# A change to a kernel

A Trainium2 kernel in raw Bass. Each change is traced through the code before it is run; then its result is given, and at the end why.

## The inputs

From the reference program:

~~~python
kernel_name = 'mk_gnn_resnorm_d1_gnn_r8_ed59f7'
~~~

The reference program's inputs, by name, type and shape:

~~~text
x: float32 [6250, 128]
src: int32 [200000]
dst: int32 [200000]
edge_attr_20: float32 [200000, 20]
edge_weight: float32 [200000]
L0_gnn_W_in2f: float32 [128, 128]
L0_gnn_W_filt1: float32 [20, 128]
L0_gnn_b_filt1: float32 [128]
L0_gnn_W_filt2: float32 [128, 128]
L0_gnn_b_filt2: float32 [128]
L0_gnn_W_out1: float32 [128, 128]
L0_gnn_b_out1: float32 [128]
L0_gnn_W_out2: float32 [128, 128]
L0_gnn_b_out2: float32 [128]
~~~

## The kernel

This version passes the check below. Parts that the changes do not touch are left out, as marked.

~~~python
import math
from contextlib import ExitStack
import concourse.bass as bass
import numpy as np
from concourse import mybir
from concourse.alu_op_type import AluOpType as ALU
P = 128
NODES, DIM, RBF = 6250, 128, 20
EDGES = 200000
TILES = 4
GROUP = TILES * P
GROUPS = -(-EDGES // GROUP)
QUAD = 4
UNIT = 24
ROUTED_AT = (3, 6, 10, 13, 17, 20, 23)
PER_UNIT = len(ROUTED_AT)
# ... lines 17 to 19 left out
UNITS = -(-GROUPS // UNIT)
SLOTS = UNITS * UNIT
# ... lines 22 to 27 left out
HALF = UNIT // 2
ROUTES = PER_UNIT * (UNITS - 1)
TABLES = 4
PER_QUAD = QUAD * TILES
PAIRS = (GROUPS + 1) // 2
STRIPS = 2
STRIP = P // STRIPS
SLOT_TILES = 7
BUCKETS = STRIPS * SLOT_TILES
BUCKET = 448
SLOT_ROWS = SLOT_TILES * P
MOVING = 3 * DIM + 2
RING = SLOT_TILES
ROW = DIM + 1
CHUNK = 4 * P
FULL_CHUNKS = NODES // CHUNK
NODE_ROWS = -(-NODES // P) * P
TABLE_ROWS = NODE_ROWS + P
WINDOW_ROWS = TABLE_ROWS
LAST_H = WINDOW_ROWS - FULL_CHUNKS * CHUNK
# ... lines 48 to 50 left out
ROUND = 1.5 * 2.0 ** 23
BAND = 32
WEIGHT_COL = HALF * TILES
WINDOW_COL = 2 * HALF * TILES
SLOT_COL = WINDOW_COL + HALF
COLS = SLOT_COL + 4 * TILES
# ... lines 57 to 73 stand in the diff
ACT = mybir.ActivationFunctionType
AX_X = mybir.AxisListType.X
# ... lines 76 to 94 left out
def is_at(g, n):
    return isinstance(g[0], int) and g[1] == n
# ... lines 97 to 156 left out
    before = sum(taken((0, n), y) is not None for n in range(m[1]) for y in range(RING))
# ... lines 158 to 164 left out
def chunk_number(c):
    return 2 * c[0] + c[1]
def after_chunk(c):
    return 2 * c[0] + (c[1] + 1)
def landed_chunk(c):
    return 16 * c[0] + 16 * (c[1] // 2 + 1)
# ... lines 171 to 176 left out
def build(nc, t):
    with ExitStack() as ctx:
        def sb(name, shape, dt):
            return ctx.enter_context(nc.sbuf_tensor(name, shape, dt))
        def sem(name):
            return ctx.enter_context(nc.semaphore(name))
# ... lines 183 to 188 left out
        h_parts = dram("h_parts", (WINDOW_ROWS, 3 * DIM), BF16)
# ... lines 190 to 192 left out
        def at(offset, name, shape, dt):
            return nc.alloc_sbuf_tensor_at(name, shape, dt, offset=arena + offset)
# ... lines 195 to 202 left out
        minus_ln2 = sb("minus_ln2", [P, P], F32)
        ones_bias = sb("ones_bias", [P, P], BF16)
        w_in = sb("w_in", [P, DIM], F32)
        w_f1 = sb("w_f1", [P, DIM], F32)
        w_f2 = sb("w_f2", [P, DIM], F32)
        w_o1 = sb("w_o1", [P, DIM], F32)
        w_o2 = sb("w_o2", [P, DIM], F32)
# ... lines 210 to 214 left out
        edge_cols = sb("edge_cols", [P, 2 * UNITS, COLS], F32)
# ... lines 216 to 233 left out
        x_rows_at = -(-nc.sbuf_base // 32) * 32
        sb("x_rows_space", [P, NODE_ROWS // P * DIM + 8], F32)
        x_rows = nc.alloc_sbuf_tensor_at("x_rows", [P, NODE_ROWS // P * DIM], F32, offset=x_rows_at)
        stats = sb("stats", [P, 2, 4, 6], F32)
        mean_var = sb("mean_var", [P, 2, 4, 2], F32)
# ... lines 239 to 245 stand in the diff
        rank_max = sb("rank_max", [P, 1], F32)
        crowded = sb("crowded", [P, 1], F32)
        crowd = sb("crowd", [1, 1], F32)
        local_parts = sb("local_parts", [P, ROUTES, TILES, 2], BF16)
        slot_node = sb("slot_node", [P, RING, SLOT_TILES], F32)
        src_i = at(0, "src_i", [P, SLOTS * TILES], I32)
        weight_c = at(6528, "weight_c", [P, SLOTS * TILES], F32)
        dst_g = at(13056, "dst_g", [QUADS, QUAD, GROUP], I32)
# ... lines 254 to 272 stand in the diff
        moving = at(51296, "moving", [P, TILES, MOVING], BF16)
        message_r = at(54400, "message_r", [P, TILES, DIM], F32)
        rest_r = at(56448, "rest_r", [P, TILES, DIM], F32)
        h_rows = at(0, "h_rows", [P, 2, TILES, 3, DIM], BF16)
        h_sum = at(6144, "h_sum", [P, 2, GROUP], F32)
# ... lines 278 to 285 left out
        zeros = nc.alloc_sbuf_tensor_at("zeros", [P, TABLE_ROWS // (FIFTHS * P) * DIM], F32, offset=x_rows_at)
        pre_psum = ctx.enter_context(nc.psum_tensor("pre_psum", [P, 2, GROUP], F32))
        both_psum = ctx.enter_context(nc.psum_tensor("both_psum", [P, 2, GROUP], F32))
        unit_psum = ctx.enter_context(nc.psum_tensor("unit_psum", [P, 2, GROUP], F32))
        total_psum = ctx.enter_context(nc.psum_tensor("total_psum", [P, 2, GROUP], F32))
# ... lines 291 to 297 stand in the diff
        dve_step = sem("dve_step")
# ... lines 299 to 307 stand in the diff
        dst_i_loaded = [sem(f"dst_i_loaded{b}") for b in range(2)]
        window_loaded = [sem(f"window_loaded{i}") for i in range(QUAD)]
# ... lines 310 to 315 left out
        table_added = [sem(f"table_added{k}") for k in range(TABLES)]
        rows_gathered = [sem(f"rows_gathered{b}") for b in range(2)]
        h_sum_step, pool_turns = sem("h_sum_step"), sem("pool_turns")
        x_rows_loaded = sem("x_rows_loaded")
        parts_loaded = [sem(f"parts_loaded{b}") for b in range(2)]
        e_half, e_agg_t, e_agg_sb = sem("e_half"), sem("e_agg_t"), sem("e_agg_sb")
        e_pre, e_clamp, e_exp, e_ln, e_hidden = (sem(n) for n in ("e_pre", "e_clamp", "e_exp", "e_ln", "e_hidden"))
# ... lines 323 to 329 stand in the diff
        ring_done, node_done, hot_done = sem("ring_done"), sem("node_done"), sem("hot_done")
        taken_done, acc_done = sem("taken_done"), sem("acc_done")
        filter_psum, gather_psum = both_psum[:, 0, :], both_psum[:, 1, :]
        block = ctx.enter_context(nc.Block())
        def run_groups(eng, step):
# ... lines 335 to 339 left out
            for i in range(LAST_UNIT, GROUPS + 4):
                step((0, i))
        def run_units(eng, unit, rest):
            for u in range(-1, PEELED):
                unit((0, u * UNIT))
# ... lines 345 to 357 stand in the diff
            with eng.Fori(0, CHUNK_PAIRS) as j:
                step((j, CHUNK_FILL))
                step((j, CHUNK_FILL + 1))
            for i in range(CHUNK_FILL + 2 * CHUNK_PAIRS, CHUNKS + 3):
                step((0, i))
# ... lines 363 to 368 stand in the diff
                eng.wait_ge(s, through(g0, kind))
        def rows_landed(eng, g, kind):
            g0 = last_before(g, kind, QUAD)
            if g0 is not None:
                for k in range(TABLES):
# ... lines 374 to 399 stand in the diff
                         ).then_inc(spans_stored, 16)
            sp.wait_ge(dst16_made, 1)
            sp.dma_start(dst16.rearrange("(p e) -> p e", p=QUADS), dst_g16[:, :]).then_inc(edges16_stored, 16)
            sp.wait_ge(src16_made, 1)
            sp.dma_start(src16.rearrange("(p e) -> p e", p=QUADS), src_g16[:, :]).then_inc(edges16_stored, 16)
            sp.wait_ge(spans_stored, 32)
            sp.dma_start(base_all[:, :], base_d.partition_broadcast(P)).then_inc(spans_loaded, 16)
            sp.dma_start(spread_row[:, :], spread_d.partition_broadcast(1)).then_inc(spans_loaded, 16)
            def load_features(quad):
                b = quad[1] % 2
                if not isinstance(quad[0], int) or quad[1] >= 2:
                    sp.wait_ge(pre_done, through_pair((quad[0], 2 * quad[1] - 3)))
                sp.dma_start(f_t[:, b, :], t["f_t"][bass.ds(quad_number(quad) * P, P), :]).then_inc(f_loaded[b], 16)
            def load_dst(g):
                i = g[1] % QUAD
                done_with(sp, pick_done, g, every, QUAD)
                sp.dma_start(dst_b[:, i, :], dst16[bass.ds(number(g) * GROUP, GROUP)].partition_broadcast(P)
                             ).then_inc(dst_b_loaded[i], 16)
            def load_src(g, kind):
                i = g[1] % QUAD
                done_with(sp, same_done, g, kind, QUAD)
# ... lines 421 to 441 stand in the diff
                i = g[1] % QUAD
                start = sp.value_load(base_row[0:1, bass.ds(number(g), 1)], min_val=0, max_val=3 * (NODES - 1))
                done_with(sp, gather_done, g, every, QUAD)
                sp.dma_start(window[:, i, :],
                             h_parts.rearrange("n (k d) -> (n k) d", k=3)[bass.ds(start, P), :]
                             ).then_inc(window_loaded[i], 16)
            def load_dst_rows(quad):
                b = quad[1] % 2
                if not isinstance(quad[0], int) or quad[1] >= 2:
                    for k in range(2):
                        sp.wait_ge(rows_gathered[k], 128 * (UNIT // QUAD) * quad[0] + 128 * (quad[1] - 1))
                sp.dma_start(dst_i[:, b, :], t["dst_cols"][:, bass.ds(quad_number(quad) * PER_QUAD, PER_QUAD)]
# ... lines 454 to 460 stand in the diff
                sp.dma_start(x_rows[:, full // P * DIM:NODE_ROWS // P * DIM], t["x"][full:NODE_ROWS, :]
                             ).then_inc(x_rows_loaded, 16)
# ... lines 463 to 470 stand in the diff
                if not isinstance(g[0], int) or g[1] >= QUAD:
                    load_dst(g)
                load_window(g)
                if plain(g[1]) and (not isinstance(g[0], int) or g[1] >= QUAD):
# ... lines 475 to 504 left out
            def load_tables(c):
                b, tiles = c[1] % 2, tiles_of(c)
# ... lines 507 to 517 left out
        def _(pool):
# ... lines 519 to 526 left out
            pool.iota(row_id[:, :], pattern=[[0, 1]], base=0, channel_multiplier=1,
                      allow_small_or_imprecise_dtypes=True).then_inc(consts_made, 1)
            pool.iota(spare_row[:, :], pattern=[[0, 1]], base=NODE_ROWS, channel_multiplier=1,
                      allow_small_or_imprecise_dtypes=True).then_inc(consts_made, 1)
            pool.iota(order_bits[:, :], pattern=[[0, 1]], base=63 + 127, channel_multiplier=-1
                      ).then_inc(consts_made, 1)
            pool.wait_ge(const_step, 2)
            pool.affine_select(out=earlier[:, :], in_=earlier[:, :], compare_op=ALU.is_ge, fill=0.0, base=-1,
                               pattern=[[1, P]], channel_multiplier=-1).then_inc(consts_made, 1)
            pool.affine_select(out=ident[:, :], in_=ident[:, :], compare_op=ALU.not_equal, fill=1.0, base=0,
# ... lines 537 to 546 stand in the diff
            def scatter(g, kind):
# ... lines 548 to 558 stand in the diff
                        pool.sem_inc(pool_turns, 1)
                    pool.indirect_dma_start(tables[table], bass.IndirectOffsetOnAxis(index[:, i, k:k + 1], 0),
                                            total[:, i, k, 0:DIM], None, compute_op=ALU.add
                                            ).then_inc(table_added[table], 16)
            def gather(g):
                i, quad = g[1] % QUAD, (g[0], g[1] // QUAD)
                pool.wait_ge(dst_i_loaded[quad[1] % 2], quad_landed(quad))
                done_with(pool, h_dst_done, g, every, 2)
                pool.sem_inc(pool_turns, 1)
# ... lines 568 to 580 left out
            with pool.If(is_narrow):
                run_groups(pool, step_narrow)
# ... lines 583 to 590 stand in the diff
                if is_chunk(c):
                    b, n = c[1] % 2, tiles_of(c) * DIM
                    pool.wait_ge(parts_loaded[b], 16 * TABLES * c[0] + 16 * TABLES * (c[1] // 2 + 1))
                    previous(pool, e_agg_t, c, after_chunk)
                    pool.tensor_tensor(half_sum[:, b, 0:n], parts[:, b, 0, 0:n], parts[:, b, 1, 0:n],
                                       ALU.add).then_inc(e_half, 1)
            run_last_layers(pool, last_layers)
        @block.scalar
        def _(act):
            for dest, name in ((w_in, "w_in"), (w_f2, "w_f2"), (w_o2, "w_o2")):
                act.dma_start(dest[:, :], t[name]).then_inc(consts_loaded, 16)
            for dest, name in ((b_f2, "b_f2"), (b_o2, "b_o2")):
                act.dma_start(dest[:, :], t[name].partition_broadcast(P)).then_inc(consts_loaded, 16)
# ... lines 604 to 632 stand in the diff
            is_narrow = act.value_load(narrow[0:1, 0:1], min_val=0, max_val=1)
# ... lines 634 to 674 left out
            def weigh_h_dst(g, kind):
# ... lines 676 to 684 left out
                for k in range(TILES):
# ... lines 686 to 688 left out
                    last = act.activation(h_dst[:, b, d], source, ACT.Copy,
# ... lines 690 to 906 left out
            def last_layers(i):
# ... lines 908 to 923 left out
                if is_chunk(c):
                    b, tiles = c[1] % 2, tiles_of(c)
# ... lines 926 to 934 left out
            for b in range(2):
                act.wait_ge(out_stored[b], landed_chunk((0, CHUNKS - 1 - (CHUNKS - 1 - b) % 2)))
        @block.vector
        def _(dve):
            dve.wait_ge(dst_loaded, 16)
            dve.tensor_reduce(dst_low[:, :], dst_g[:, :, :], AX_X, ALU.min).then_inc(spans_made, 1)
            dve.tensor_reduce(dst_high[:, :], dst_g[:, :, :], AX_X, ALU.max).then_inc(dve_step, 1)
            dve.wait_ge(spans_made, 1)
# ... lines 943 to 950 stand in the diff
                                         ).then_inc(order_made, 1)
                dve.wait_ge(order_made, 1)
                order = order_bits[:, 0:1].bitcast(F32)
                dve.tensor_scalar(order_twice[:, :], order, 2.0, None, ALU.mult).then_inc(order_made, 1)
                dve.tensor_copy(message[:, :, :, DIM:ROW].rearrange("p b k a -> p (b k a)"),
                                order.to_broadcast([P, 3 * TILES])).then_inc(order_made, 1)
                dve.tensor_scalar(row_third[:, :], row_id[:, :], 1.0, 1.0 / 3.0, ALU.subtract, ALU.mult
                                  ).then_inc(order_made, 1)
                dve.wait_ge(order_made, 4)
                dve.tensor_scalar(row_up[:, :], row_third[:, :], ROUND, None, ALU.add).then_inc(order_made, 1)
                dve.wait_ge(order_made, 5)
                dve.tensor_scalar(row_node[:, :], row_up[:, :], ROUND, None, ALU.subtract).then_inc(order_made, 1)
            def make_biases():
                dve.wait_ge(consts_loaded, 16 * 8)
                dve.wait_ge(bias_mm, 1)
                dve.tensor_tensor(bias_tmp[:, 0, 0, :], total_psum[:, 0, 0:DIM], b_f2[:, :], ALU.add
                                  ).then_inc(dve_step, 1)
                dve.tensor_tensor(bias_tmp[:, 1, 0, :], total_psum[:, 0, DIM:2 * DIM], b_o2[:, :], ALU.add
                                  ).then_inc(dve_step, 1)
                steps = 6
                for part in range(3):
                    dve.wait_ge(dve_step, steps)
                    dve.tensor_copy(bias_hi[:, :, part, :], bias_tmp[:, :, part, :]).then_inc(dve_step, 1)
                    steps += 1
                    if part < 2:
                        dve.wait_ge(dve_step, steps)
                        dve.tensor_tensor(bias_tmp[:, :, part + 1, :], bias_tmp[:, :, part, :], bias_hi[:, :, part, :],
                                          ALU.subtract).then_inc(dve_step, 1)
                        steps += 1
                dve.memset(bias_f[:, :, :], 0.0).then_inc(dve_step, 1)
                dve.memset(bias_o[:, :, :], 0.0).then_inc(dve_step, 1)
                dve.wait_ge(dve_step, steps + 2)
                for which, dest in enumerate((bias_f, bias_o)):
                    for part in range(3):
                        q = 32 * part
                        dve.tensor_copy(dest[q:q + 1, :, :], bias_hi[q:q + 1, which:which + 1, part, :]
# ... lines 987 to 1041 stand in the diff
                dve.tensor_scalar(edge_cols[:, :, WINDOW_COL:WINDOW_COL + HALF],
                                  base_all[:, :].rearrange("p (h i) -> p h i", i=HALF), row_node[:, 0:1], None, ALU.add
                                  ).then_inc(window_cols_made, 1)
                dve.tensor_scalar(base_row[:, :], base_all[0:1, :], 3.0, None, ALU.mult).then_inc(dve_step, 1)
                dve.tensor_reduce(widest[:, :], spread_row[:, :], AX_X, ALU.max).then_inc(dve_step, 1)
                dve.wait_ge(dve_step, 3)
                dve.wait_ge(crowd_mm, 1)
                dve.tensor_scalar(crowd[:, :], unit_psum[0:1, 0, 0:1], float(EDGES), widest[:, :], ALU.mult, ALU.add
                                  ).then_inc(dve_step, 1)
                dve.wait_ge(dve_step, 4)
# ... lines 1052 to 1074 stand in the diff
                if not exists(g):
                    return
# ... lines 1077 to 1093 left out
            def finish_hidden(pair):
                if not exists_pair(pair):
                    return
                first = pair[1] % 2 * 2
# ... lines 1098 to 1465 left out
            def last_layers(i):
# ... lines 1467 to 1474 left out
                if is_chunk(c):
                    b, tiles = c[1] % 2, tiles_of(c)
                    dve.wait_ge(e_inv, after_chunk(c))
                    previous(dve, out_stored[b], c, landed_chunk)
                    for k in range(tiles):
                        d = slice(k * DIM, (k + 1) * DIM)
                        last = dve.tensor_scalar(out_rows[:, b, d], y_rows[:, b, d], mean_var[:, b, k, 0:1],
# ... lines 1482 to 1484 left out
                if is_chunk(c):
                    b, tiles = c[1] % 2, tiles_of(c)
# ... lines 1487 to 1492 left out
                    for k in range(tiles):
                        last = dve.bn_stats(stats[:, b, k, :], y_rows[:, b, k * DIM:(k + 1) * DIM])
# ... lines 1495 to 1497 left out
                    for k in range(tiles):
                        last = dve.bn_aggr(mean_var[:, b, k, :], stats[:, b, k, :])
                    last.then_inc(e_aggr, 1)
                c = i
                if is_chunk(c):
                    b, n = c[1] % 2, tiles_of(c) * P
                    dve.wait_ge(e_ln, after_chunk(c))
                    dve.scalar_tensor_tensor(hidden[:, b, 0:n], pre_psum[:, b, 0:n], b_o1[:, 0:1], soft[:, b, 0:n],
                                             ALU.add, ALU.max).then_inc(e_hidden, 1)
            dve.wait_ge(x_rows_loaded, 32)
# ... lines 1508 to 1548 stand in the diff
                if not exists_pair(pair):
                    return
                quad = (pair[0], pair[1] // 2)
                pe.wait_ge(f_loaded[quad[1] % 2], quad_landed(quad))
                if not isinstance(pair[0], int) or pair[1] > 0:
                    pe.wait_ge(hidden_done, through_pair((pair[0], pair[1] - 1)))
                for a in range(2):
                    row = (2 * (pair[1] % 2) + a) * BAND
                    last = pe.matmul(pre_psum[:, a, :], w_f1[row:row + BAND, :], f_t[row:row + BAND, quad[1] % 2, :],
                                     start=True, stop=True)
                last.then_inc(pre_done, 1)
            def second_layer(g):
# ... lines 1561 to 1566 left out
                for k in range(TILES):
                    d = slice(k * DIM, (k + 1) * DIM)
                    last = pe.matmul(filter_psum[:, d], hidden[:, g[1] % QUAD, k * P:(k + 1) * P], w_f2[:, :],
                                     start=False, stop=(k == TILES - 1))
                last.then_inc(filter_done, 1)
            def sum_repeated(g, kind):
# ... lines 1573 to 1578 left out
                for k in range(TILES):
                    d = slice(k % 2 * ROW, (k % 2 + 1) * ROW)
                    last = pe.matmul(total_psum[:, k // 2, d], same[:, b, k, :], message[:, b, k, :],
                                     start=True, stop=True)
                last.then_inc(total_mm_done, 1)
            def gather(g):
# ... lines 1585 to 1590 left out
                for k in range(TILES):
                    last = pe.matmul(gather_psum[:, k * DIM:(k + 1) * DIM], pick[:, g[1] % 2, k * P:(k + 1) * P],
                                     window[:, i, :], start=True, stop=True)
                last.then_inc(gather_done, 1)
            def route(m, k):
# ... lines 1596 to 1607 left out
                for tile in range(TILES):
                    last = pe.matmul(unit_psum[:, k % 2, 0:MOVING], route_hot[:, tile, k * P:(k + 1) * P],
                                     moving[:, tile, :], start=(tile == 0), stop=(tile == TILES - 1))
                last.then_inc(route_mm_done, 1)
            def sum_slots(m, x):
# ... lines 1613 to 1615 left out
                first, final = x == first_taken(m), x == last_taken(m)
# ... lines 1617 to 1622 left out
                for part in range(3):
                    for strip in range(STRIPS):
                        rows = slice(strip * STRIP, (strip + 1) * STRIP)
# ... lines 1626 to 1890 left out
~~~

## The check

Each version is built for the chip and then run in the instruction-level simulator with its race detector on. The run must end, and the outputs must be finite and agree with the reference within bounds. A version can fail by a data race, a semaphore race, a deadlock, NaN or inf, wrong values, a read of memory that it has not written, or a refusal by the build. The simulator fills memory that was never written with NaN and refuses most reads of bytes that still belong to an earlier tile. The race detector takes semaphore waits and drains, with what follows from them, as order. Queue order serves between TensorE's matmuls and transposes, except in the row-tile case below; on another engine it does not order a compute instruction's write after an earlier compute instruction's read, whatever the distance. It also counts as data races, when nothing orders them, two engines on one PSUM bank and 32-partition quadrant, reads included; two matmuls from different row tiles of one tiling mode into one bank and quadrant; and two Pool instructions in which different Q7 cores both read or both write the same 16 partitions, the cores being counted from each operand's start partition. A wait on an engine's compute instruction covers its earlier compute instructions. Most reads of SBUF or PSUM bytes last written under another tensor's name are refused, padding included.

## Change 1, to the kernel above

~~~diff
--- before.py
+++ after.py
@@ -57,17 +57,20 @@
 LN2 = math.log(2.0)
 EXP_ARG_MAX = 41.0
 EPS = 1e-5
-META_HOTS, META_STEPS = 20, 49
+H_BUFFERS = 4
+X_PARTS = (0, 4, 8, 13)
+ZEROS_BY_CHUNK = (0, 2, 4, 6, 8, 9, 11, 12, 14, 15, 17, 18, 19, 20)
 CONSTS = 10
 BIAS_ROWS = 96
 CHUNKS = FULL_CHUNKS + 1
 CHUNK_FILL = 4
 CHUNK_PAIRS = (FULL_CHUNKS - 2 - CHUNK_FILL) // 2
 FIFTHS = 5
-ZEROED = 16 * FIFTHS * TABLES
+ZEROED = 16 * FIFTHS
 assert LAST_OUT == P and LAST_H == 2 * P and RBF < BAND and QUAD * BAND == P
-assert TABLE_ROWS % (FIFTHS * P) == 0 and FULL_CHUNKS // 2 - 1 == FIFTHS
+assert TABLE_ROWS % (FIFTHS * P) == 0
 assert BUCKETS * BUCKET == NODE_ROWS > NODES and RING == PER_UNIT == SLOT_TILES and UNIT % 4 == 0 and HALF % 4 == 0
+assert X_PARTS[-1] == CHUNKS == len(ZEROS_BY_CHUNK) - 1 < BUCKETS and ZEROS_BY_CHUNK[-1] >= FIFTHS * TABLES
 assert LAST_UNIT < GROUPS <= LAST_UNIT + 7
 F32, BF16 = mybir.dt.float32, mybir.dt.bfloat16
 I32, U16 = mybir.dt.int32, mybir.dt.uint16
@@ -239,7 +242,10 @@
         ln_var = sb("ln_var", [P, 2, 4], F32)
         inv_dev = sb("inv_dev", [P, 2, 4], F32)
         eps_col = sb("eps_col", [P, 1], F32)
-        acc_t = sb("acc_t", [P, NODE_ROWS], F32)
+        acc_at = -(-nc.sbuf_base // 32) * 32
+        sb("acc_space", [P, WINDOW_ROWS + 8], F32)
+        acc_t = nc.alloc_sbuf_tensor_at("acc_t", [P, NODE_ROWS], F32, offset=acc_at)
+        x_t = nc.alloc_sbuf_tensor_at("x_t", [P, WINDOW_ROWS], F32, offset=acc_at)
         node_iota = sb("node_iota", [P, SLOT_ROWS], U16)
         earlier = sb("earlier", [P, P], BF16)
         ones_col = sb("ones_col", [P, 1], F32)
@@ -254,19 +260,18 @@
         src_g = at(21248, "src_g", [QUADS, QUAD, GROUP], I32)
         dst_g16 = at(29440, "dst_g16", [QUADS, QUAD * GROUP], U16)
         src_g16 = at(33536, "src_g16", [QUADS, QUAD * GROUP], U16)
-        x_t = at(37632, "x_t", [P, 2, CHUNK], F32)
-        h_out = at(41728, "h_out", [P, 2, 4, 3, DIM], BF16)
-        h_rest = at(47872, "h_rest", [P, 2, 4, DIM], F32)
-        bucket = at(51968, "bucket", [P, ROUTES * TILES], F32)
-        local = at(53760, "local", [P, ROUTES * TILES], F32)
-        src_r = at(55552, "src_r", [P, ROUTES * TILES], I32)
-        in_bucket = at(58496, "in_bucket", [P, BUCKETS, ROUTES * TILES], BF16)
-        rank = at(71040, "rank", [P, ROUTES * TILES], F32)
-        rank_part = at(72832, "rank_part", [P, ROUTES * TILES], F32)
-        bias_tmp = at(74880, "bias_tmp", [P, 2, 3, DIM], F32)
-        bias_hi = at(77952, "bias_hi", [P, 2, 3, DIM], BF16)
-        base_all = at(79488, "base_all", [P, SLOTS], F32)
-        spread_row = at(81120, "spread_row", [1, SLOTS], F32)
+        h_out = at(37632, "h_out", [P, H_BUFFERS, 4, 3, DIM], BF16)
+        h_rest = at(49920, "h_rest", [P, 2, 4, DIM], F32)
+        bucket = at(54016, "bucket", [P, ROUTES * TILES], F32)
+        local = at(55808, "local", [P, ROUTES * TILES], F32)
+        src_r = at(57600, "src_r", [P, ROUTES * TILES], I32)
+        in_bucket = at(60544, "in_bucket", [P, BUCKETS, ROUTES * TILES], BF16)
+        rank = at(73088, "rank", [P, ROUTES * TILES], F32)
+        rank_part = at(74880, "rank_part", [P, 2, ROUTES * TILES], F32)
+        bias_tmp = at(78720, "bias_tmp", [P, 2, 3, DIM], F32)
+        bias_hi = at(81792, "bias_hi", [P, 2, 3, DIM], BF16)
+        base_all = at(83328, "base_all", [P, SLOTS], F32)
+        spread_row = at(84960, "spread_row", [1, SLOTS], F32)
         ring = at(0, "ring", [P, RING, SLOT_TILES, MOVING], BF16)
         scat_hot = at(37856, "scat_hot", [P, RING, BUCKET], BF16)
         route_hot = at(44128, "route_hot", [P, TILES, SLOT_ROWS], BF16)
@@ -291,7 +296,7 @@
         dst_loaded, src_loaded = sem("dst_loaded"), sem("src_loaded")
         src_cols_loaded, cols_loaded, consts_loaded = sem("src_cols_loaded"), sem("cols_loaded"), sem("consts_loaded")
         src_routed_loaded = sem("src_routed_loaded")
-        zeros_made, tables_zeroed = sem("zeros_made"), sem("tables_zeroed")
+        zeros_made, tables_zeroed = sem("zeros_made"), [sem(f"table_zeroed{k}") for k in range(TABLES)]
         const_step, consts_made = sem("const_step"), sem("consts_made")
         dst16_made, src16_made, edges16_stored = sem("dst16_made"), sem("src16_made"), sem("edges16_stored")
         spans_made, spans_stored, spans_loaded = sem("spans_made"), sem("spans_stored"), sem("spans_loaded")
@@ -299,9 +304,9 @@
         cols_made, window_cols_made, flag_made = sem("cols_made"), sem("window_cols_made"), sem("flag_made")
         order_made = sem("order_made")
         bias_mm, bias_made = sem("bias_mm"), sem("bias_made")
-        x_t_loaded = [sem(f"x_t_loaded{b}") for b in range(2)]
+        x_t_loaded = [sem(f"x_t_loaded{k}") for k in range(len(X_PARTS) - 1)]
         h_mm, h_hi, h_left, h_mid, h_lo = (sem(n) for n in ("h_mm", "h_hi", "h_left", "h_mid", "h_lo"))
-        h_stored = [sem(f"h_stored{b}") for b in range(2)]
+        h_stored = [sem(f"h_stored{b}") for b in range(H_BUFFERS)]
         f_loaded = [sem(f"f_loaded{b}") for b in range(2)]
         dst_b_loaded = [sem(f"dst_b_loaded{i}") for i in range(QUAD)]
         src_b_loaded = [sem(f"src_b_loaded{i}") for i in range(QUAD)]
@@ -323,7 +328,9 @@
         e_out, e_row, e_stats, e_aggr = sem("e_out"), sem("e_row"), sem("e_stats"), sem("e_aggr")
         e_ln_var, e_inv, e_norm = sem("e_ln_var"), sem("e_inv"), sem("e_norm")
         out_stored = [sem(f"out_stored{b}") for b in range(2)]
-        meta_step, meta_mm, crowd_mm = sem("meta_step"), sem("meta_mm"), sem("crowd_mm")
+        bucket_step, bucket_hot, local_step = sem("bucket_step"), sem("bucket_hot"), sem("local_step")
+        count_mm, rank_taken, rank_summed = sem("count_mm"), sem("rank_taken"), sem("rank_summed")
+        slots_step, crowd_made, crowd_mm = sem("slots_step"), sem("crowd_made"), sem("crowd_mm")
         acc_zeroed = sem("acc_zeroed")
         hi_done, rest_done, mid_done, lo_done = (sem(n) for n in ("hi_done", "rest_done", "mid_done", "lo_done"))
         local_done, route_hot_done, route_mm_done = sem("local_done"), sem("route_hot_done"), sem("route_mm_done")
@@ -345,13 +352,9 @@
             with eng.Fori(0, LOOPS) as j:
                 unit((j, PEELED * UNIT))
             rest()
-        def run_chunks(eng, step, last):
-            step((0, 0), CHUNK // P)
-            step((0, 1), CHUNK // P)
-            with eng.Fori(0, FULL_CHUNKS // 2 - 1) as j:
-                step((j, 2), CHUNK // P)
-                step((j, 3), CHUNK // P)
-            step((0, FULL_CHUNKS), last // P)
+        def run_chunks(step):
+            for n in range(CHUNKS):
+                step((0, n), (LAST_H if n == CHUNKS - 1 else CHUNK) // P)
         def run_last_layers(eng, step):
             for i in range(-2, CHUNK_FILL):
                 step((0, i))
@@ -363,6 +366,9 @@
         def previous(eng, s, c, count, n=2):
             if not isinstance(c[0], int) or c[1] >= n:
                 eng.wait_ge(s, count(plus(c, -n)))
+        def h_landed(eng):
+            for b in range(H_BUFFERS):
+                eng.wait_ge(h_stored[b], 16 * len(range(b, CHUNKS, H_BUFFERS)))
         def done_with(eng, s, g, kind=every, n=0):
             g0 = last_before(g, kind, n)
             if g0 is not None:
@@ -374,26 +380,25 @@
                     eng.wait_ge(table_added[k], adds_before(g0, kind, TILES, k))
         @block.sync
         def _(sp):
-            def load_x_t(c, tiles):
-                b, n = c[1] % 2, chunk_number(c)
-                previous(sp, h_mm, c, after_chunk)
-                sp.dma_start(x_t[:, b, 0:tiles * P], t["x_t"][:, bass.ds(n * CHUNK, tiles * P)]
-                             ).then_inc(x_t_loaded[b], 16)
+            def load_x_t(part):
+                rows = slice(X_PARTS[part] * CHUNK, min(X_PARTS[part + 1] * CHUNK, WINDOW_ROWS))
+                sp.dma_start(x_t[:, rows], t["x_t"][:, rows]).then_inc(x_t_loaded[part], 16)
             def store_h(c, tiles):
-                b, n = c[1] % 2, chunk_number(c)
                 sp.wait_ge(h_lo, after_chunk(c))
-                sp.dma_start(h_parts[bass.ds(n * CHUNK, tiles * P), :].rearrange("(p t) d -> p t d", t=tiles),
-                             h_out[:, b, 0:tiles, :, :].rearrange("p t k d -> p t (k d)")
-                             ).then_inc(h_stored[b], 16)
+                sp.dma_start(h_parts[bass.ds(chunk_number(c) * CHUNK, tiles * P), :]
+                             .rearrange("(p t) d -> p t d", t=tiles),
+                             h_out[:, c[1] % H_BUFFERS, 0:tiles, :, :].rearrange("p t k d -> p t (k d)")
+                             ).then_inc(h_stored[c[1] % H_BUFFERS], 16)
             sp.dma_start(dst_g[:, :, :], t["dst"].rearrange("(p g e) -> p g e", p=QUADS, e=GROUP)
                          ).then_inc(dst_loaded, 16)
+            load_x_t(0)
             sp.dma_start(src_r[:, :], t["src_routed"]).then_inc(src_routed_loaded, 16)
-            sp.dma_start(src_i[:, :], t["src_cols"]).then_inc(src_cols_loaded, 16)
-            load_x_t((0, 0), CHUNK // P)
-            load_x_t((0, 1), CHUNK // P)
-            sp.dma_start(weight_c[:, :], t["weight_cols"]).then_inc(cols_loaded, 16)
             sp.dma_start(src_g[:, :, :], t["src"].rearrange("(p g e) -> p g e", p=QUADS, e=GROUP)
                          ).then_inc(src_loaded, 16)
+            load_x_t(1)
+            load_x_t(2)
+            sp.dma_start(src_i[:, :], t["src_cols"]).then_inc(src_cols_loaded, 16)
+            sp.dma_start(weight_c[:, :], t["weight_cols"]).then_inc(cols_loaded, 16)
             sp.wait_ge(spans_made, 2)
             sp.dma_start(base_d.rearrange("(p g) -> p g", p=QUADS), dst_low[:, :]).then_inc(spans_stored, 16)
             sp.dma_start(spread_d.rearrange("(p g) -> p g", p=QUADS), dst_spread[:, :]
@@ -421,21 +426,19 @@
                 sp.dma_start(src_b[:, i, :, :].rearrange("p k e -> p (k e)"),
                              src16[bass.ds(number(g) * GROUP, GROUP)].partition_broadcast(P)
                              ).then_inc(src_b_loaded[i], 16)
-            for quad in ((0, 0), (0, 1)):
-                load_features(quad)
-            sp.wait_ge(edges16_stored, 32)
-            for i in range(QUAD):
-                load_dst((0, i))
-                if i != QUAD - 1:
-                    load_src((0, i), plain)
-            with sp.Fori(0, FULL_CHUNKS // 2 - 1) as j:
-                for b in range(2):
-                    load_x_t((j, b + 2), CHUNK // P)
-                    store_h((j, b), CHUNK // P)
-            load_x_t((0, FULL_CHUNKS), LAST_H // P)
-            store_h((0, FULL_CHUNKS - 2), CHUNK // P)
-            store_h((0, FULL_CHUNKS - 1), CHUNK // P)
-            store_h((0, FULL_CHUNKS), LAST_H // P)
+            def load_first_edges():
+                for quad in ((0, 0), (0, 1)):
+                    load_features(quad)
+                sp.wait_ge(edges16_stored, 32)
+                for i in range(QUAD):
+                    load_dst((0, i))
+                    if i != QUAD - 1:
+                        load_src((0, i), plain)
+            def store_chunk(c, tiles):
+                store_h(c, tiles)
+                if is_at(c, CHUNKS // 2):
+                    load_first_edges()
+            run_chunks(store_chunk)
             sp.wait_ge(flag_made, 1)
             is_narrow = sp.value_load(narrow[0:1, 0:1], min_val=0, max_val=1)
             def load_window(g):
@@ -454,7 +457,8 @@
                              ).then_inc(dst_i_loaded[b], 16)
             def load_rows_of_x():
                 full = FULL_CHUNKS * CHUNK
-                sp.wait_ge(tables_zeroed, ZEROED)
+                for k in range(TABLES):
+                    sp.wait_ge(tables_zeroed[k], ZEROED)
                 sp.dma_start(x_rows[:, 0:full // P * DIM].rearrange("p (c t d) -> p c t d", t=4, d=DIM),
                              t["x"][0:full, :].rearrange("(c t p) d -> p c t d", p=P, t=4)
                              ).then_inc(x_rows_loaded, 16)
@@ -463,8 +467,7 @@
             def step_narrow(g):
                 g = plus(g, 3)
                 if is_at(g, 1):
-                    for k in range(2):
-                        sp.wait_ge(h_stored[k], 16 * (FULL_CHUNKS // 2 + (k == 0)))
+                    h_landed(sp)
                     load_window((0, 0))
                 if not exists(g) or g[1] < 1:
                     return
@@ -537,10 +540,18 @@
                                pattern=[[-1, P]], channel_multiplier=1).then_inc(consts_made, 1)
             def by_half(x):
                 return x.rearrange("p (h k) -> p h k", k=HALF * TILES)
+            pool.wait_ge(src_loaded, 16)
+            pool.tensor_copy(src_g16[:, :], src_g[:, :, :].rearrange("p g e -> p (g e)")).then_inc(src16_made, 1)
             pool.wait_ge(src_cols_loaded, 16)
             pool.tensor_copy(edge_cols[:, :, 0:WEIGHT_COL], by_half(src_i[:, :])).then_inc(cols_made, 1)
             pool.wait_ge(cols_loaded, 16)
             pool.tensor_copy(edge_cols[:, :, WEIGHT_COL:WINDOW_COL], by_half(weight_c[:, :])).then_inc(cols_made, 1)
+            for b in range(1, BUCKETS):
+                pool.wait_ge(rank_taken, b + 1)
+                if b > 1:
+                    pool.wait_ge(rank_summed, b - 1)
+                pool.tensor_tensor(rank[:, :], rank[:, :], rank_part[:, b % 2, :], ALU.add).then_inc(rank_summed, 1)
+            pool.wait_ge(h_mm, CHUNKS)
             pool.memset(acc_t[:, :], 0.0).then_inc(acc_zeroed, 1)
             pool.wait_ge(flag_made, 1)
             is_narrow = pool.value_load(narrow[0:1, 0:1], min_val=0, max_val=1)
@@ -548,11 +559,12 @@
                 i = g[1] % QUAD
                 pool.wait_ge(total_done, through(g, kind))
                 pool.wait_ge(index_done, through(g, kind))
-                if is_at(g, 0):
-                    pool.wait_ge(tables_zeroed, ZEROED)
                 pool.sem_inc(pool_turns, 1)
                 for k in range(tiles_in(g)):
                     table = table_of(g, kind, k)
+                    if is_at(g, 0):
+                        pool.wait_ge(tables_zeroed[table], ZEROED)
+                        pool.sem_inc(pool_turns, 1)
                     added = adds_before(g, kind, k, table)
                     if not isinstance(g[0], int) or added > 0:
                         pool.wait_ge(table_added[table], added)
@@ -583,8 +595,7 @@
                 pool.wait_ge(route_mm_done, through_tile((0, ROUTES - 1), SLOT_TILES - 1))
             with pool.Else():
                 pool.wait_ge(cols_made, 2)
-                for b in range(2):
-                    pool.wait_ge(h_stored[b], 16 * (FULL_CHUNKS // 2 + (b == 0)))
+                h_landed(pool)
                 run_groups(pool, step_general)
             def last_layers(i):
                 c = plus(i, 1)
@@ -604,29 +615,25 @@
             def zero(k, fifth):
                 rows = bass.ds(fifth * (TABLE_ROWS // FIFTHS), TABLE_ROWS // FIFTHS)
                 act.dma_start(tables[k][rows, :].rearrange("(p r) d -> p (r d)", p=P), zeros[:, :]
-                              ).then_inc(tables_zeroed, 16)
+                              ).then_inc(tables_zeroed[k], 16)
             for dest, name in ((w_f1, "w_f1"), (w_o1, "w_o1")):
                 act.dma_start(dest[:, :], t[name]).then_inc(consts_loaded, 16)
             act.dma_start(b_o1[:, :], t["b_o1"].rearrange("(p a) -> p a", a=1)).then_inc(consts_loaded, 16)
             act.wait_ge(zeros_made, 1)
-            for fifth in range(2):
-                zero(0, fifth)
             act.preload_act_table_set("natural_log_exp_and_others")
             def split_h(c, tiles):
-                b = c[1] % 2
-                if not isinstance(c[0], int):
-                    for k in range(1 + b, TABLES, 2):
-                        zero(k, c[0])
-                else:
-                    zero(0, min(2 + c[1], FIFTHS - 1))
+                b, out = c[1] % 2, c[1] % H_BUFFERS
                 act.wait_ge(h_mm, after_chunk(c))
-                previous(act, h_stored[b], c, landed_chunk)
-                act.activation(h_out[:, b, 0:tiles, 0, :],
+                if c[1] >= H_BUFFERS:
+                    act.wait_ge(h_stored[out], 16 * (c[1] // H_BUFFERS))
+                act.activation(h_out[:, out, 0:tiles, 0, :],
                                pre_psum[:, b, 0:tiles * DIM].rearrange("p (t d) -> p t d", d=DIM), ACT.Copy
                                ).then_inc(h_hi, 1)
+                for n in range(ZEROS_BY_CHUNK[c[1]], min(ZEROS_BY_CHUNK[c[1] + 1], FIFTHS * TABLES)):
+                    zero(n // FIFTHS, n % FIFTHS)
                 act.wait_ge(h_left, after_chunk(c))
-                act.activation(h_out[:, b, 0:tiles, 1, :], h_rest[:, b, 0:tiles, :], ACT.Copy).then_inc(h_mid, 1)
-            run_chunks(act, split_h, LAST_H)
+                act.activation(h_out[:, out, 0:tiles, 1, :], h_rest[:, b, 0:tiles, :], ACT.Copy).then_inc(h_mid, 1)
+            run_chunks(split_h)
             act.wait_ge(consts_loaded, 16 * 8)
             act.wait_ge(consts_made, CONSTS)
             act.wait_ge(flag_made, 1)
@@ -943,8 +950,6 @@
             dve.wait_ge(dve_step, 1)
             dve.tensor_tensor(dst_spread[:, :], dst_high[:, :], dst_low[:, :], ALU.subtract).then_inc(spans_made, 1)
             dve.tensor_copy(dst_g16[:, :], dst_g[:, :, :].rearrange("p g e -> p (g e)")).then_inc(dst16_made, 1)
-            dve.wait_ge(src_loaded, 16)
-            dve.tensor_copy(src_g16[:, :], src_g[:, :, :].rearrange("p g e -> p (g e)")).then_inc(src16_made, 1)
             def make_order():
                 dve.wait_ge(consts_made, CONSTS)
                 dve.tensor_single_scalar(order_bits[:, :], order_bits[:, :], 23, op=ALU.arith_shift_left
@@ -987,55 +992,47 @@
                                         .to_broadcast([1, TILES, DIM])).then_inc(bias_made, 1)
             def place_routed():
                 dve.wait_ge(src_routed_loaded, 16)
-                dve.wait_ge(consts_made, CONSTS)
-                dve.tensor_scalar(rank_part[:, :], src_r[:, :], 0.5 - BUCKET / 2, 1.0 / BUCKET, ALU.add, ALU.mult
-                                  ).then_inc(meta_step, 1)
-                dve.wait_ge(meta_step, 1)
-                dve.tensor_scalar(rank[:, :], rank_part[:, :], ROUND, None, ALU.add).then_inc(meta_step, 1)
-                dve.wait_ge(meta_step, 2)
-                dve.tensor_scalar(bucket[:, :], rank[:, :], ROUND, None, ALU.subtract).then_inc(meta_step, 1)
-                dve.wait_ge(meta_step, 3)
+                dve.tensor_scalar(rank_part[:, 0, :], src_r[:, :], 0.5 - BUCKET / 2, 1.0 / BUCKET, ALU.add, ALU.mult
+                                  ).then_inc(bucket_step, 1)
+                dve.wait_ge(bucket_step, 1)
+                dve.tensor_scalar(rank[:, :], rank_part[:, 0, :], ROUND, None, ALU.add).then_inc(bucket_step, 1)
+                dve.wait_ge(bucket_step, 2)
+                dve.tensor_scalar(bucket[:, :], rank[:, :], ROUND, None, ALU.subtract).then_inc(bucket_step, 1)
+                dve.wait_ge(bucket_step, 3)
                 for b in range(BUCKETS):
                     dve.tensor_scalar(in_bucket[:, b, :], bucket[:, :], float(b), None, ALU.is_equal
-                                      ).then_inc(meta_step, 1)
+                                      ).then_inc(bucket_hot, 1)
                 dve.scalar_tensor_tensor(local[:, :], bucket[:, :], -float(BUCKET), src_r[:, :], ALU.mult, ALU.add
-                                         ).then_inc(meta_step, 1)
-                steps = 3 + BUCKETS + 1
-                dve.wait_ge(meta_step, steps)
+                                         ).then_inc(local_step, 1)
+                dve.wait_ge(local_step, 1)
                 nodes = local[:, :].rearrange("p (g k) -> p g k", k=TILES)
-                dve.tensor_copy(local_parts[:, :, :, 0], nodes).then_inc(meta_step, 1)
-                steps += 1
-                dve.wait_ge(meta_step, steps)
+                dve.tensor_copy(local_parts[:, :, :, 0], nodes).then_inc(local_step, 1)
+                dve.wait_ge(local_step, 2)
                 dve.tensor_tensor(local_parts[:, :, :, 1], nodes, local_parts[:, :, :, 0], ALU.subtract
-                                  ).then_inc(meta_step, 1)
-                steps += 1
-                assert steps == META_HOTS
-                for b in range(BUCKETS):
-                    dve.wait_ge(meta_mm, b + 1)
-                    part = rank if b == 0 else rank_part
-                    dve.wait_ge(meta_step, steps)
-                    dve.tensor_tensor(part[:, :], unit_psum[:, b % 2, 0:ROUTES * TILES], in_bucket[:, b, :], ALU.mult
-                                      ).then_inc(meta_step, 1)
-                    steps += 1
-                    if b:
-                        dve.wait_ge(meta_step, steps)
-                        dve.tensor_tensor(rank[:, :], rank[:, :], rank_part[:, :], ALU.add).then_inc(meta_step, 1)
-                        steps += 1
-                assert steps == META_STEPS - 2
-                dve.wait_ge(meta_step, steps)
+                                  ).then_inc(local_step, 1)
+            def take_ranks(b):
+                dve.wait_ge(count_mm, b + 1)
+                dve.wait_ge(bucket_hot, BUCKETS)
+                if b >= 3:
+                    dve.wait_ge(rank_summed, b - 2)
+                part = rank[:, :] if b == 0 else rank_part[:, b % 2, :]
+                dve.tensor_tensor(part, unit_psum[:, b % 2, 0:ROUTES * TILES], in_bucket[:, b, :], ALU.mult
+                                  ).then_inc(rank_taken, 1)
+            def place_slots():
+                dve.wait_ge(rank_summed, BUCKETS - 1)
+                dve.tensor_reduce(rank_max[:, :], rank[:, :], AX_X, ALU.max).then_inc(crowd_made, 1)
+                dve.wait_ge(crowd_made, 1)
+                dve.tensor_scalar(crowded[:, :], rank_max[:, :], float(STRIP) - 0.5, None, ALU.is_gt
+                                  ).then_inc(crowd_made, 1)
                 places = (bucket[:, :].rearrange("p (u c) -> p u c", c=PER_UNIT * TILES),
                           rank[:, :].rearrange("p (u c) -> p u c", c=PER_UNIT * TILES))
                 slots = edge_cols[:, 0:2 * (UNITS - 1), SLOT_COL:COLS].rearrange("p (u h) c -> p u h c", h=2)
                 n = FIRST_ROUTED * TILES
                 for half, c, d in ((0, slice(0, n), slice(0, n)), (1, slice(n, PER_UNIT * TILES), slice(0, 4 * TILES))):
                     dve.scalar_tensor_tensor(slots[:, :, half, d], places[0][:, :, c], float(STRIP), places[1][:, :, c],
-                                             ALU.mult, ALU.add).then_inc(meta_step, 1)
-                dve.memset(slots[:, :, 0, n:4 * TILES], 0.0).then_inc(meta_step, 1)
-                dve.memset(edge_cols[:, 2 * (UNITS - 1):2 * UNITS, SLOT_COL:COLS], 0.0).then_inc(meta_step, 1)
-                dve.tensor_reduce(rank_max[:, :], rank[:, :], AX_X, ALU.max).then_inc(meta_step, 1)
-                dve.wait_ge(meta_step, steps + 5)
-                dve.tensor_scalar(crowded[:, :], rank_max[:, :], float(STRIP) - 0.5, None, ALU.is_gt
-                                  ).then_inc(meta_step, 1)
+                                             ALU.mult, ALU.add).then_inc(slots_step, 1)
+                dve.memset(slots[:, :, 0, n:4 * TILES], 0.0).then_inc(slots_step, 1)
+                dve.memset(edge_cols[:, 2 * (UNITS - 1):2 * UNITS, SLOT_COL:COLS], 0.0).then_inc(slots_step, 1)
             def judge_windows():
                 dve.wait_ge(spans_loaded, 32)
                 dve.wait_ge(order_made, 6)
@@ -1052,23 +1049,28 @@
                 dve.tensor_scalar(narrow[:, :], crowd[:, :], float(WINDOW_NODES) - 0.5, None, ALU.is_lt
                                   ).then_inc(flag_made, 1)
             def split_h(c, tiles):
-                b = c[1] % 2
+                b, out = c[1] % 2, c[1] % H_BUFFERS
                 dve.wait_ge(h_hi, after_chunk(c))
                 previous(dve, h_mid, c, after_chunk)
+                previous(dve, h_lo, c, after_chunk)
                 dve.tensor_tensor(h_rest[:, b, 0:tiles, :],
                                   pre_psum[:, b, 0:tiles * DIM].rearrange("p (t d) -> p t d", d=DIM),
-                                  h_out[:, b, 0:tiles, 0, :], ALU.subtract).then_inc(h_left, 1)
+                                  h_out[:, out, 0:tiles, 0, :], ALU.subtract).then_inc(h_left, 1)
+                take_ranks(c[1])
                 dve.wait_ge(h_mid, after_chunk(c))
                 dve.wait_ge(h_left, after_chunk(c))
-                dve.tensor_tensor(h_out[:, b, 0:tiles, 2, :], h_rest[:, b, 0:tiles, :], h_out[:, b, 0:tiles, 1, :],
+                dve.tensor_tensor(h_out[:, out, 0:tiles, 2, :], h_rest[:, b, 0:tiles, :], h_out[:, out, 0:tiles, 1, :],
                                   ALU.subtract).then_inc(h_lo, 1)
-                if is_at(c, 0):
-                    make_order()
-                if is_at(c, 1):
-                    place_routed()
-                    judge_windows()
-                    make_biases()
-            run_chunks(dve, split_h, LAST_H)
+            make_order()
+            place_routed()
+            run_chunks(split_h)
+            for b in range(CHUNKS, BUCKETS):
+                take_ranks(b)
+            place_slots()
+            judge_windows()
+            make_biases()
+            dve.wait_ge(slots_step, 4)
+            dve.wait_ge(local_step, 3)
             dve.wait_ge(flag_made, 1)
             is_narrow = dve.value_load(narrow[0:1, 0:1], min_val=0, max_val=1)
             def compare_src(g, kind):
@@ -1508,41 +1510,44 @@
             run_last_layers(dve, last_layers)
         @block.tensor
         def _(pe):
-            pe.wait_ge(consts_loaded, 16 * 8)
-            pe.wait_ge(consts_made, CONSTS)
-            pe.matmul(total_psum[:, 0, 0:DIM], minus_ln2[:, :], w_f2[:, :], start=True, stop=True)
-            pe.matmul(total_psum[:, 0, DIM:2 * DIM], minus_ln2[:, :], w_o2[:, :], start=True, stop=True
-                      ).then_inc(bias_mm, 1)
-            def count_in_buckets():
-                for b in range(BUCKETS):
-                    counts = unit_psum[:, b % 2, 0:ROUTES * TILES].rearrange("p (g k) -> p g k", k=TILES)
-                    here = in_bucket[:, b, :].rearrange("p (g k) -> p g k", k=TILES)
-                    pe.wait_ge(meta_step, META_HOTS)
-                    if b >= 2:
-                        pe.wait_ge(meta_step, META_HOTS + (1 if b == 2 else 2 * b - 4))
-                    pe.matmul(counts, earlier[:, :], here, start=True, stop=False)
-                    for a in range(1, TILES):
-                        last = pe.matmul(counts[:, :, a:TILES], ones_bias[:, :], here[:, :, 0:TILES - a],
-                                         start=False, stop=(a == TILES - 1))
-                    last.then_inc(meta_mm, 1)
-                pe.wait_ge(meta_step, META_STEPS + 4)
-                pe.matmul(unit_psum[0:1, 0, 0:1], crowded[:, 0:1], ones_col[:, 0:1], start=True, stop=True
-                          ).then_inc(crowd_mm, 1)
+            def make_biases():
+                pe.matmul(total_psum[:, 0, 0:DIM], minus_ln2[:, :], w_f2[:, :], start=True, stop=True)
+                pe.matmul(total_psum[:, 0, DIM:2 * DIM], minus_ln2[:, :], w_o2[:, :], start=True, stop=True
+                          ).then_inc(bias_mm, 1)
+            def count_in_bucket(b):
+                counts = unit_psum[:, b % 2, 0:ROUTES * TILES].rearrange("p (g k) -> p g k", k=TILES)
+                here = in_bucket[:, b, :].rearrange("p (g k) -> p g k", k=TILES)
+                pe.wait_ge(bucket_hot, b + 1)
+                if b >= 2:
+                    pe.wait_ge(rank_taken, b - 1)
+                pe.matmul(counts, earlier[:, :], here, start=True, stop=False)
+                for a in range(1, TILES):
+                    last = pe.matmul(counts[:, :, a:TILES], ones_bias[:, :], here[:, :, 0:TILES - a],
+                                     start=False, stop=(a == TILES - 1))
+                last.then_inc(count_mm, 1)
             def node_features(c, tiles):
-                b = c[1] % 2
-                pe.wait_ge(x_t_loaded[b], landed_chunk(c))
+                b, n = c[1] % 2, chunk_number(c) * CHUNK
+                pe.wait_ge(x_t_loaded[max(k for k in range(len(X_PARTS)) if X_PARTS[k] <= c[1])], 16)
                 previous(pe, h_left, c, after_chunk)
-                x3 = x_t[:, b, 0:tiles * P].rearrange("d (p k) -> d k p", k=tiles)
+                x3 = x_t[:, n:n + tiles * P].rearrange("d (p k) -> d k p", k=tiles)
                 for k in range(tiles):
                     last = pe.matmul(pre_psum[:, b, k * DIM:(k + 1) * DIM], x3[:, k, :], w_in[:, :],
                                      start=True, stop=True)
                 last.then_inc(h_mm, 1)
-                if is_at(c, 1):
-                    count_in_buckets()
-            run_chunks(pe, node_features, LAST_H)
+                count_in_bucket(c[1])
+            pe.wait_ge(consts_loaded, 16 * 8)
+            pe.wait_ge(consts_made, CONSTS)
+            run_chunks(node_features)
+            for b in range(CHUNKS, BUCKETS):
+                count_in_bucket(b)
+            make_biases()
+            pe.wait_ge(crowd_made, 2)
+            pe.wait_ge(rank_taken, BUCKETS)
+            pe.matmul(unit_psum[0:1, 0, 0:1], crowded[:, 0:1], ones_col[:, 0:1], start=True, stop=True
+                      ).then_inc(crowd_mm, 1)
             pe.wait_ge(bias_made, 6)
             pe.wait_ge(order_made, 6)
-            pe.wait_ge(h_left, FULL_CHUNKS + 1)
+            pe.wait_ge(h_left, CHUNKS)
             pe.wait_ge(flag_made, 1)
             is_narrow = pe.value_load(narrow[0:1, 0:1], min_val=0, max_val=1)
             def first_layer(pair):
~~~

### Trace

1. The diff in order.
   - Constants: META_* removed; `H_BUFFERS`, `X_PARTS`, `ZEROS_BY_CHUNK` added; `ZEROED` goes from 320 to 80.
   - `acc_t` and `x_t` share one offset.
   - Arena offsets move: `h_out` has four buffers, `rank_part` two.
   - `tables_zeroed` becomes a list, `x_t_loaded` and `h_stored` become longer lists; meta sems become nine named ones.
   - `run_chunks` is unrolled; `h_landed` is new.
   - SP: x_t arrives in three parts, edge loads move to after chunk 6.
   - Pool: takes the `src_g16` cast and the rank sums, then the late `acc_t` memset.
   - Pool scatter: per-table zero waits.
   - ACT: `split_h` with spread zeroing.
   - DVE: `make_order` and `place_routed` come first, `take_ranks` per chunk, then `place_slots`.
   - PE: bucket counts interleaved with chunks, biases late.

2. Numbers. NODE_ROWS = 6272, TABLE_ROWS = WINDOW_ROWS = 6400, FULL_CHUNKS = 12, CHUNKS = 13, BUCKETS = 14, LAST_H = 256. `ZEROS_BY_CHUNK` has 14 entries ending in 20, so 13 < 14 and 20 >= 20 hold. 6400 % 640 = 0. The asserts pass.

3. Do `x_t` and `acc_t` collide? `acc_space` is 6408 floats; the aligned start costs at most 28 bytes and `x_t` needs 6400 floats, leaving 32 bytes spare. PE reads `x_t` after `x_t_loaded[k] >= 16`: chunk 0 uses k = 0, chunk 7 uses k = 1, chunk 12 uses k = 2 since 13 <= 12 is false. One DMA per semaphore. Pool waits `h_mm >= CHUNKS`, hence after all PE reads and all loads, and memsets the whole of `acc_t`. Later reads find bytes under the name `acc_t`.

4. Offsets in bytes. `h_out` is 4*4*3*128*2 = 12288, 37632 to 49920. `h_rest` is 4096, to 54016. `bucket` and `local` are 1792 each, to 57600. `src_r` ends at 59392. `in_bucket` is 12544, 60544 to 73088. `rank` ends at 74880; `rank_part` is 3584, to 78464. `bias_tmp` 78720 to 81792, `bias_hi` to 83328, `base_all` 1632 to 84960, `spread_row` to 86592. No overlaps among them. The old end was 82752. The arena's size and its other tenants are in left-out lines, so whether 3840 more bytes fit is not shown. The total cannot be formed; visible growth outside the arena is about 544 bytes.

5. h pipeline, chunks 0, 5 and 12. Chunk 0: PE writes `pre_psum[:, 0]`, `h_mm` = 1; ACT writes part 0, `h_hi` = 1; DVE writes `h_rest[:, 0]`, `h_left` = 1; ACT part 1, `h_mid` = 1; DVE part 2 after `h_mid` and `h_left`; SP stores on `h_lo` = 1. Chunk 5: PE waits `h_left >= 4`, chunk 3's last PSUM read, ACT's read being covered through `h_hi`. ACT waits `h_stored[1] >= 16*1`, chunk 1's store. DVE waits `h_mid >= 4` and `h_lo >= 4`, so both old readers of `h_rest[:, 1]` are finished. Chunk 12: buffer 0, `h_stored[0] >= 48`, which is chunks 0, 4 and 8. A store on one semaphore is issued only after the previous one landed, so no partial counts mix. `h_landed` waits for 64, 48, 48, 48, matching 4, 3, 3, 3 stores.

6. Can two engines meet in one PSUM bank? ACT reads bank b of `pre_psum` before `h_hi`, DVE after it, PE again only after `h_left`. ACT on chunk c+1 is in the other bank. Clean.

7. Bucket counts. PE bucket b waits `bucket_hot >= b + 1`, and for b >= 2 `rank_taken >= b - 1`, the read of b-2 from the same `unit_psum` bank. 448 columns fit the bank. The start=True matmul covers all columns before the accumulating ones, and no other group opens in that bank meanwhile.

8. Rank sums across DVE and Pool. DVE b = 0 writes `rank`; b = 1 `rank_part[:, 1]`; b = 2 `rank_part[:, 0]`, whose earlier DVE reader closed at `bucket_step` 2. b = 3 waits `rank_summed >= 1`, Pool's read of part 1. b = 13 waits 11, the sum for b = 11. Pool b = 1 waits `rank_taken >= 2`, covering `rank` too; b = 2 adds `rank_summed >= 1`; b = 13 waits 14 and 12. All operands are SBUF, so the rule that GpSimd cannot touch PSUM, on the Trainium skill's PSUM page, is kept.

9. Is there a wait cycle? DVE at bucket 3 needs Pool, which needs `src_loaded`, `src_cols_loaded`, `cols_loaded`. SP issues all of those before its first wait. SP then waits `spans_made`, `dst16_made` (early DVE) and `src16_made` (Pool after its constants). ACT at chunk 4 needs SP's store 0, which needs only `h_lo` = 1. SP after chunk 6 waits `edges16_stored`, already issued. Pool's `h_mm` wait follows sum 13, which needs PE buckets 12 and 13; bucket 13 waits `rank_taken >= 12`, met. PE then runs biases and waits `crowd_made >= 2`, which DVE supplies after `rank_summed >= 13`. DVE waits `crowd_mm`, then `bias_mm`, both issued by then. No cycle.

10. DVE counters. `local_step` reaches 3, `slots_step` 2 + 2 = 4, `crowd_made` 2, `order_made` 6. `dve_step`: 1, `base_row` 2, `widest` 3, `crowd` 4, bias 5 and 6; `steps = 6` still agrees. `place_routed` drops its `consts_made` wait, but `make_order` in front has it, and its own inputs are only `src_r`. Other engines waiting on `flag_made` are ordered after every slot and local_parts write, since a wait covers earlier DVE instructions.

11. The crowd matmul overwrites `unit_psum` bank 0: `rank_taken >= BUCKETS` covers the bucket 12 read, and `crowd_made >= 2` covers `crowded`.

12. Zeroing. Chunk n issues indices ZEROS_BY_CHUNK[n] up to the next: 0, 1 at chunk 0, 8 at chunk 4, 19 at chunk 12; all 20 once, five per table, so 80 is the full count of each. Waiting for the total of a DMA semaphore is sound by the skill's DMA page, as only the full count means landed. SP waits all four before `x_rows` overwrites `zeros`. Scatter waits only in group 0, for `tables_zeroed[table]`. Does group 0 reach all four tables? It has four full tiles and TABLES = 4; `table_of` is left out, though one tile per table is the evident reading. Extra `pool_turns` increments matter only if somebody waits on it; no printed line does.

13. Arena reuse by `route_hot`, `scat_hot` and `ring` over `h_out`, which SP's DMAs read. The old `h_out` (41728 to 47872) already overlapped `scat_hot` and `route_hot`. Window loads follow `h_landed(sp)`, gathers follow windows, and the first routed group is 3. `ring` now touches 37632 to 37828 too, but ring rows come from routing matmuls fed by `route_hot`, hence later. The `moving` overlap with `h_rest` and `bucket` is behind `flag_made`. `src_g` is now read by Pool; `rank_summed` orders that before DVE's flag.

14. Weighing. The interleaving, counts and buffers close. The riskiest new access is `acc_t`'s memset over `x_t`, closed by `pool.wait_ge(h_mm, CHUNKS)`. What stays open is unseen: arena extent and `table_of`. The forecast is that the version passes.

Verdict before the run: it passes the check (chance of passing: 77 in 100).

### Result

The version passed the check.

## Why change 1 passed

A near version failed with a semaphore race:

~~~text
SemaphoreRace: PE (I-16261) waits for semaphore $126 x_t_loaded >= 16, which can be met by SP (I-91) (incremented it to 16) and also by SP (I-95) (incremented it to 48): on hardware the wait may pass after either.
~~~

From that version to this one:

~~~diff
--- before.py
+++ after.py
@@ -305,5 +305,5 @@
         order_made = sem("order_made")
         bias_mm, bias_made = sem("bias_mm"), sem("bias_made")
-        x_t_loaded = sem("x_t_loaded")
+        x_t_loaded = [sem(f"x_t_loaded{k}") for k in range(len(X_PARTS) - 1)]
         h_mm, h_hi, h_left, h_mid, h_lo = (sem(n) for n in ("h_mm", "h_hi", "h_left", "h_mid", "h_lo"))
         h_stored = [sem(f"h_stored{b}") for b in range(H_BUFFERS)]
@@ -383,5 +383,5 @@
             def load_x_t(part):
                 rows = slice(X_PARTS[part] * CHUNK, min(X_PARTS[part + 1] * CHUNK, WINDOW_ROWS))
-                sp.dma_start(x_t[:, rows], t["x_t"][:, rows]).then_inc(x_t_loaded, 16)
+                sp.dma_start(x_t[:, rows], t["x_t"][:, rows]).then_inc(x_t_loaded[part], 16)
             def store_h(c, tiles):
                 sp.wait_ge(h_lo, after_chunk(c))
@@ -1528,5 +1528,5 @@
             def node_features(c, tiles):
                 b, n = c[1] % 2, chunk_number(c) * CHUNK
-                pe.wait_ge(x_t_loaded, 16 * sum(first <= c[1] for first in X_PARTS))
+                pe.wait_ge(x_t_loaded[max(k for k in range(len(X_PARTS)) if X_PARTS[k] <= c[1])], 16)
                 previous(pe, h_left, c, after_chunk)
                 x3 = x_t[:, n:n + tiles * P].rearrange("d (p k) -> d k p", k=tiles)
~~~

The place most easily broken is the loading of `x_t`. SP issues `load_x_t(0)`, `load_x_t(1)` and `load_x_t(2)` with no wait between them, so all three can be in flight while PE waits for part 0.

`x_t_loaded = [sem(f"x_t_loaded{k}") ...]` with `.then_inc(x_t_loaded[part], 16)` gives each part its own count. PE waits for 16 on the entry its chunk needs: entry 0 for chunks 0 to 3, 1 for 4 to 7, 2 for 8 to 12. Only one DMA raises each semaphore, so 16 can mean only that this part landed.

The near version used one semaphore and `16 * sum(first <= c[1] for first in X_PARTS)`: 16, then 32, then 48. The message says that PE's wait for 16 can be met by I-91 (to 16) and also by I-95 (to 48). These are likely the DMAs of parts 0 and 2.

The rule for the verdict comes from the message: different increments can meet one wait. The Trainium skill's DMA page gives the chip's reason. A DMA's engines finish independently, so another DMA's early increments can fill the count while part of the first is still stale. It asks for one semaphore per in-flight slot. Stale `x_t` columns on a chip are not run.

The trace in hindsight. The forecast was right. Step 3 decided the point the near version fails on: `x_t_loaded[k] >= 16` for the chunk's k, and "One DMA per semaphore". Step 5 closes the same question for `h_stored`, where each buffer's next store follows ACT's wait for the previous one. Step 14 named the `acc_t` memset as riskiest; it is closed by `pool.wait_ge(h_mm, CHUNKS)`, but the near run points at the part loads. Step 4's arena extent, step 12's `table_of` and step 13's ring and routing order rested on left-out lines. The pass settles for the checker that the layout builds and that no race was found there; it settles nothing about the chip.

To carry over. When a load is split into several DMAs issued without waits between them, check that each part a consumer waits for separately has its own semaphore; on one shared semaphore, a threshold below the total of all the parts does not identify which part has landed.
